# A change to a kernel

A Trainium2 kernel in raw Bass. Each change is traced through the code before it is run; then its result is given, and at the end why.

## The inputs

From the reference program:

~~~python
kernel_name = 'mk_flamingo_gated_d1_seqx_r4_157ac0'
~~~

The reference program's inputs, by name, type and shape:

~~~text
x: float32 [32, 128, 512]
ctx_2048: float32 [32, 128, 512]
g_xattn: float32 [1]
g_ffn: float32 [1]
L0_xattn_Wq: float32 [512, 512]
L0_xattn_bq: float32 [512]
L0_xattn_Wk: float32 [512, 512]
L0_xattn_bk: float32 [512]
L0_xattn_Wv: float32 [512, 512]
L0_xattn_bv: float32 [512]
L0_xattn_Wo: float32 [512, 512]
L0_xattn_bo: float32 [512]
L0_ffn_weight: float32 [512, 512]
L0_ffn_bias: float32 [512]
L0_ffn_x_tensor_scale: float32 []
~~~

## The kernel

This version passes the check below. Parts that the changes do not touch are left out, as marked.

~~~python
from contextlib import ExitStack
import concourse.bass as bass
from concourse import mybir
F32 = mybir.dt.float32
F32R = mybir.dt.float32r
BF16 = mybir.dt.bfloat16
I32 = mybir.dt.int32
ALU = mybir.AluOpType
ACT = mybir.ActivationFunctionType
AX_X = mybir.AxisListType.X
UNROLL = 4
EPS = 1e-5
EXPONENT = 0x7F800000
F8_MAX, F4_MAX = 448.0, 6.0
MASKED = -1e30
class Tile:
    def __init__(self, n, k):
        self.n, self.k = n, k
    def __sub__(self, d):
        return Tile(self.n, self.k - d)
    def __add__(self, d):
        return Tile(self.n, self.k + d)
    def done(self, each=1, ring=1):
        at = (self.k // ring + 1) * each
        return at if self.n is None else self.n * (UNROLL // ring * each) + at
    def link(self, each, j):
        return self.done(each) - (each - j)
    def index(self):
        return self.k if self.n is None else self.n * UNROLL + self.k
def build(nc, x, ctx_in, g_xattn, g_ffn, Wq, bq, Wk, bk, Wv, bv, Wo, bo, Wf, bf, x_scale, out):
    NT, P, D = x.shape
    H, HD = 16, 32
    KC = D // P
    QD = 32
    NQ = P // QD
    NPI = 4
    PAIR = 2 * H
    BLK = 16
    NB = D // BLK
    LAST = NT + 2
    LOOP0 = 6
    LOOPS = (NT - 2 - LOOP0) // UNROLL
    LOOP1 = LOOP0 + UNROLL * LOOPS
    LN, QS = 5, 8
    T0 = Tile(None, 0)
    def valid(t):
        return t.n is not None or 0 <= t.k < NT
    def wait(eng, sem, t, each=1, ring=1):
        if valid(t):
            eng.wait_ge(sem, t.done(each, ring))
    with ExitStack() as stack:
        def sb(name, shape, dt=F32):
            return stack.enter_context(nc.sbuf_tensor(name, shape, dt))
        def sem(name):
            return stack.enter_context(nc.semaphore(name))
# ... lines 56 to 64 left out
        bvB = sb("bvB", [P, D])
        gbo = sb("gbo", [P, D])
        gbf = sb("gbf", [P, D])
        braw = sb("braw", [P, 2, D])
        half = sb("half", [P, 1])
        g2 = sb("g2", [P, 2])
        tg = sb("tg", [P, 2])
# ... lines 72 to 82 left out
        QA = sb("QA", [P, 2, D])
        KA = sb("KA", [P, D])
        KBD = sb("KBD", [P, NQ, D])
        vN = sb("vN", [P, 2, D])
        v_dram = nc.dram_tensor("v_scratch", [2, P, D], F32, kind="Internal").ap()
        VV = sb("VV", [P, 2, D])
# ... lines 89 to 91 left out
        PT = sb("PT", [P, D])
        PBD = sb("PBD", [P, NQ, D])
# ... lines 94 to 111 left out
        ln2 = sb("ln2", [P, 16])
        blk = sb("blk", [P, 8, NB])
        bhi = [oTh, oTl]
        wraw = [sb("wraw0", [P, KC, D]), sb("wraw1", [P, KC, D]), KBD, PBD]
        wraw.append(wraw[0])
        wblk = braw[:, :, :].rearrange("p a (i b) -> p (a i) b", b=KC * NB)
        banks = [stack.enter_context(nc.psum_tensor(f"bank{b}", [P, D], F32)) for b in range(8)]
        b_Wo, b_cT, b_Q, b_K, b_V, b_S, b_PV, b_oT = banks
        b_xT, b_F = b_oT, b_K
        b_dT = b_cT[:, 0:D // 2].bitcast(BF16)
        W_BANK = [0, 1, 2, 3, 4, 5, 6, 0, 5, 6, 0, 5, 0, 6, 0, 6]
        def bank_free(m):
            return max([n + 1 for n in range(m) if W_BANK[n] == W_BANK[m]], default=0)
        x_in = [sem("x_in0"), sem("x_in1")]
        c_in = [sem("c_in0"), sem("c_in1")]
        v_out = [sem("v_out0"), sem("v_out1")]
        v_in = [sem("v_in0"), sem("v_in1")]
        stored = [sem("stored0"), sem("stored1")]
        const_in, w_in, wz = sem("const_in"), [sem(f"w_in{i}") for i in range(5)], sem("wz")
        set_pool, set_dve, set_act, set_pe = sem("set_pool"), sem("set_dve"), sem("set_act"), sem("set_pe")
        set_hi, set_lo, wq_dve, wq_pool = sem("set_hi"), sem("set_lo"), sem("wq_dve"), sem("wq_pool")
        set_wf, kbd_zero, pbd_zero = sem("set_wf"), sem("kbd_zero"), sem("pbd_zero")
        ln1_dve, ln1_ag, ln1_pow, xhat_ok, xb_ok = sem("ln1_dve"), sem("ln1_ag"), sem("ln1_pow"), sem("xhat_ok"), sem("xb_ok")
        xT_mm, xT_hi, xT_lo = sem("xT_mm"), sem("xT_hi"), sem("xT_lo")
        cT_mm, cT_hi, cT_lo = sem("cT_mm"), sem("cT_hi"), sem("cT_lo")
        Q_mm, K_mm, V_mm = sem("Q_mm"), sem("K_mm"), sem("V_mm")
        QA_ok, KA_ok, KBD_ok, vN_ok, vraw_ok = sem("QA_ok"), sem("KA_ok"), sem("KBD_ok"), sem("vN_ok"), sem("vraw_ok")
# ... lines 139 to 141 left out
        Wo_mm, x1_ok, x1b_ok = sem("Wo_mm"), sem("x1_ok"), sem("x1b_ok")
# ... lines 143 to 146 left out
        fs_ok, out_ok = sem("fs_ok"), sem("out_ok")
        def blocks(ap):
            return ap.rearrange("p (b k) -> p b k", k=BLK)
        def per_block(ap, nb=NB):
            return ap.unsqueeze(2).to_broadcast([P, nb, BLK])
        def groups(ap):
            return ap.rearrange("p (b g) -> p b g", g=PAIR)
        def per_group(ap):
            return ap.unsqueeze(2).to_broadcast([P, H, PAIR])
        def by_head(ap):
            return ap.rearrange("p (h d) -> p h d", d=HD)
        def by_token(ap):
            return ap.rearrange("p (v h) -> p h v", h=H)
        def steps(eng, step, setup=()):
            for s in range(LOOP0):
                step(Tile(None, s))
                if s < len(setup):
                    setup[s]()
            with eng.Fori(0, LOOPS) as n:
                for u in range(UNROLL):
                    step(Tile(n, LOOP0 + u))
            for s in range(LOOP1, LAST + 1):
                step(Tile(None, s))
        block = stack.enter_context(nc.Block())
        @block.sync
        def _(sp):
            def load_w(i, w):
                sp.dma_start(wraw[i][:, :, :], w.rearrange("(a p) k -> p a k", p=P)).then_inc(w_in[i], 16)
            def dram_row(t):
                return t.index() if t.n is None else sp.snap(t.index())
            def load_x(t):
                src = x[dram_row(t), :, :]
                wait(sp, xhat_ok, t - 2)
                wait(sp, xb_ok, t - 2)
                sp.dma_start(xin[:, t.k % 2, :], src).then_inc(x_in[t.k % 2], 16)
            def load_c(t):
                src = ctx_in[dram_row(t), :, :]
                wait(sp, cT_mm, t - 2)
                sp.dma_start(cin[:, t.k % 2, :], src).then_inc(c_in[t.k % 2], 16)
            load_x(T0)
            load_w(0, Wq)
            load_c(T0)
            load_w(1, Wk)
            load_w(2, Wv)
            load_x(T0 + 1)
            load_c(T0 + 1)
            load_w(3, Wo)
            sp.wait_ge(set_pe, KC)
            load_w(4, Wf)
            def step(s):
                if valid(s + 2):
                    load_x(s + 2)
                if valid(s):
                    wait(sp, PV_mm, s - 2)
                if valid(s + 2):
                    load_c(s + 2)
                t = s
                if valid(t):
                    slot = t.k % 2
                    wait(sp, v_in[slot], t - 2, 16, 2)
                    sp.wait_ge(vN_ok, t.done())
                    sp.dma_start(v_dram[slot], vN[:, slot, :]).then_inc(v_out[slot], 16)
                    sp.wait_ge(v_out[slot], t.done(16, 2))
                    sp.dma_start(VV[:, slot, :].rearrange("p (q d) -> p q d", d=HD),
                                 v_dram[slot].rearrange("(q m) (g d) -> (m g) q d", m=2 * NQ, g=H))\
                        .then_inc(v_in[slot], 16)
                t = s - 3
                if valid(t):
                    dst = out[dram_row(t), :, :]
                    sp.wait_ge(out_ok, t.done())
                    sp.dma_start(dst, obuf[:, t.k % 2, :]).then_inc(stored[t.k % 2], 16)
            steps(sp, step)
            for slot in range(2):
                sp.wait_ge(stored[slot], 16 * (NT // 2))
        @block.gpsimd
        def _(pool):
# ... lines 223 to 228 left out
            pool.tensor_copy(ident16[:, :], ident[:, :]).then_inc(set_pool, 1)
            def first_rsqrt(t, stats, chain, signal):
                pool.wait_ge(chain, t.link(LN, 2))
                pool.tensor_tensor(stats[:, 9:10], stats[:, 8:9], half[:, :], ALU.pow).then_inc(signal, 1)
            def residual(t):
                wait(pool, x1_ok, t - 4)
                if t.n is None and t.k == 0:
                    pool.wait_ge(set_dve, 2)
                pool.tensor_tensor(xb[:, t.k % 4, :], xin[:, t.k % 2, :], gbo[:, :], ALU.add).then_inc(xb_ok, 1)
            def wait_normalise(t):
                pool.wait_ge(ln1_dve, t.done(LN))
                wait(pool, xT_mm, t - 2)
            def normalise(t):
                pool.tensor_scalar(xhat[:, t.k % 2, :], xin[:, t.k % 2, :], ln1[:, 11:12], ln1[:, 12:13],
                                   ALU.add, ALU.mult).then_inc(xhat_ok, 1)
            def step(s):
                t = s + 1
                if valid(t):
                    first_rsqrt(t, ln1, ln1_dve, ln1_pow)
                    residual(t)
                    wait_normalise(t)
                t = s - 3
                if valid(t):
                    pool.wait_ge(sq_ok, t.done())
                    wait(pool, xdq_ok, t - 1)
                    pool.tensor_tensor(rq[:, :], sq[:, :], cq[:, :], ALU.subtract).then_inc(rq_ok, 1)
                t = s + 1
                if valid(t):
                    normalise(t)
                t = s - 1
                if valid(t):
                    pool.wait_ge(rec_ok, t.done())
                    wait(pool, PT_ok, t - 1)
                    pool.tensor_tensor(groups(pn[:, :]), groups(pe_[:, :]), per_group(srec[:, :]),
                                       ALU.mult).then_inc(pn_ok, 1)
                t = s - 2
                if valid(t):
                    first_rsqrt(t, ln2, ln2_dve, ln2_pow)
                    wait(pool, out_ok, t - 2)
                    pool.tensor_tensor(x1b[:, t.k % 2, :], x1[:, :], gbf[:, :], ALU.add).then_inc(x1b_ok, 1)
                t = s
                if valid(t):
                    pool.wait_ge(vraw_ok, t.done())
                    if t.n is None and t.k == 0:
                        pool.wait_ge(const_in, 16 * 8)
                    pool.tensor_tensor(vN[:, t.k % 2, :], vN[:, t.k % 2, :], bvB[:, :], ALU.add).then_inc(vN_ok, 1)
                t = s - 3
                if valid(t):
                    pool.wait_ge(fs_ok, t.done())
                    wait(pool, stored[t.k % 2], t - 2, 16, 2)
                    pool.tensor_tensor(obuf[:, t.k % 2, :], fs[:, :], x1b[:, t.k % 2, :], ALU.add)\
                        .then_inc(out_ok, 1)
                t = s - 2
                if valid(t):
                    pool.wait_ge(blk_ok, t.done(QS))
                    wait(pool, sq_ok, t - 1)
                    pool.tensor_tensor(blocks(yq[:, :]), blocks(xh2[:, :]), per_block(blk[:, 7, :]),
                                       ALU.mult).then_inc(y_ok, 1)
                t = s + 1
                if valid(t):
                    low_ctx(t)
            def low_ctx(t):
                pool.wait_ge(cT_hi, t.done(2))
                pool.tensor_tensor(cTl[:, :], cTf[:, :], cTh[:, :].bitcast(F32), ALU.subtract).then_inc(cT_lo, 1)
            def behind_step0():
                pool.wait_ge(set_pe, 4 * KC)
                pool.memset(PBD[:, :, :], 0.0).then_inc(pbd_zero, 1)
                pool.wait_ge(wq_dve, 2)
                pool.partition_all_reduce(wst[:, 1:2], wst[:, 0:1], P, bass.bass_isa.ReduceOp.max)\
                    .then_inc(wq_pool, 1)
            first_rsqrt(T0, ln1, ln1_dve, ln1_pow)
            wait_normalise(T0)
            normalise(T0)
            residual(T0)
            low_ctx(T0)
            pool.wait_ge(set_pe, 3 * KC)
            pool.memset(KBD[:, :, :], 0.0).then_inc(kbd_zero, 1)
            steps(pool, step, [behind_step0])
        @block.scalar
        def _(act):
            for b, src in enumerate((bq, bk)):
                act.dma_start(braw[0:QD + 1:QD, b, :], src.unsqueeze(0).to_broadcast([2, D])).then_inc(const_in, 16)
            for dst, src, n in ((g2[:, 0:1], g_xattn, 1), (g2[:, 1:2], g_ffn, 1), (gbo[:, :], bo, D),
                                (gbf[:, :], bf, D), (bvB[:, :], bv, D)):
                act.dma_start(dst, src.unsqueeze(0).to_broadcast([P, n])).then_inc(const_in, 16)
            act.dma_start(ts[:, :], x_scale.to_broadcast([P, 1])).then_inc(const_in, 16)
            def high(i):
                for k in range(KC):
                    m = KC * i + k
                    act.wait_ge(set_pe, m + 1)
                    act.activation(WTh[i][:, k, :], banks[W_BANK[m]][:, :], ACT.Copy).then_inc(set_hi, 1)
            def high_x(t):
                act.wait_ge(xT_mm, t.done())
                wait(act, Q_mm, t - 1)
                act.activation(xTh[:, :], b_xT[:, :], ACT.Copy).then_inc(xT_hi, 1)
            def high_ctx(t):
                act.wait_ge(cT_mm, t.done())
                wait(act, V_mm, t - 1)
                act.activation(cTh[:, :], b_cT[:, :], ACT.Copy).then_inc(cT_hi, 1)
                wait(act, cT_lo, t - 1)
                act.activation(cTf[:, :], b_cT[:, :], ACT.Copy).then_inc(cT_hi, 1)
            def weight_f():
                for part in range(2):
                    act.wait_ge(set_pe, 4 * KC + part + 1)
                    act.activation(WfT[:, 2 * part:2 * part + 2, :].rearrange("p a n -> p (a n)"),
                                   b_Wo[:, :].bitcast(BF16), ACT.Copy).then_inc(set_wf, 1)
            def step(s):
                t = s - 2
                if valid(t):
                    act.wait_ge(oT_mm, t.done())
                    wait(act, Wo_mm, t - 1)
                    act.activation(oTh[:, :], b_oT[:, :], ACT.Copy).then_inc(oT_hi, 1)
                t = s - 1
                if valid(t):
                    act.wait_ge(sx_ok, t.done())
                    wait(act, pn_ok, t - 1)
                    act.activation(pe_[:, :], sx[:, :], ACT.Exp).then_inc(exp_ok, 1)
                t = s - 3
                if valid(t):
                    act.wait_ge(dT_mm, t.done())
                    wait(act, F_mm, t - 1)
                    act.activation(xdT[:, :], b_dT, ACT.Copy).then_inc(xdT_ok, 1)
                if valid(s + 1):
                    high_x(s + 1)
                t = s - 1
                if valid(t):
                    act.wait_ge(PT_ok, t.done())
                    wait(act, PV_mm, t - 1)
                    if t.n is None and t.k == 0:
                        act.wait_ge(pbd_zero, 1)
                    for c in range(NQ):
                        q = slice(QD * c, QD * c + QD)
                        last = act.activation(PBD[q, c, :], PT[q, :], ACT.Copy)
                    last.then_inc(PBD_ok, 1)
                t = s - 2
                if valid(t):
                    act.wait_ge(ln2_std, t.done())
                    wait(act, y_ok, t - 1)
                    act.activation(xh2[:, :], x1[:, :], ACT.Identity, bias=ln2[:, 11:12],
                                   scale=ln2[:, 12:13]).then_inc(xh2_ok, 1)
                t = s
                if valid(t):
                    act.wait_ge(V_mm, t.done())
                    wait(act, v_out[t.k % 2], t - 2, 16, 2)
                    act.activation(vN[:, t.k % 2, :], b_V[:, :], ACT.Copy).then_inc(vraw_ok, 1)
                t = s - 3
                if valid(t):
                    act.wait_ge(F_mm, t.done())
                    wait(act, out_ok, t - 1)
                    act.activation(fs[:, :], b_F[:, :], ACT.Copy, scale=oscale[:, :]).then_inc(fs_ok, 1)
                if valid(s + 1):
                    high_ctx(s + 1)
                t = s
                if valid(t):
                    act.wait_ge(KA_ok, t.done())
                    wait(act, S_mm, t - 1)
                    if t.n is None and t.k == 0:
                        act.wait_ge(kbd_zero, 1)
                    for j in range(NQ):
                        q = slice(QD * j, QD * j + QD)
                        last = act.activation(KBD[q, j, :], KA[q, :], ACT.Copy)
                    last.then_inc(KBD_ok, 1)
            high(0)
            act.wait_ge(const_in, 16 * 8)
            act.activation(tg[:, :], g2[:, :], ACT.Tanh).then_inc(set_act, 1)
            act.wait_ge(set_dve, 1)
            for b in range(2):
                act.activation(bias[b][0:1, :], braw[0:1, b, :], ACT.Copy).then_inc(set_act, 1)
                act.activation(bhi[b][QD:QD + 1, :], braw[QD:QD + 1, b, :], ACT.Copy).then_inc(set_act, 1)
            high_x(T0)
            high(1)
            high_ctx(T0)
            high(2)
            steps(act, step, [lambda: high(3), lambda: None, weight_f])
        @block.vector
        def _(dve):
            made = [0]
            def chain(ins):
                made[0] += 1
                ins.then_inc(wz, 1)
                dve.wait_ge(wz, made[0])
            def link(ins, signal, t, each, j):
                ins.then_inc(signal, 1)
                dve.wait_ge(signal, t.link(each, j))
            for z in (maskA[:, :], maskB[:, :]):
                dve.memset(z, 0.0)
# ... lines 415 to 417 left out
            for row, r in ((0, 0), (QD, 1)):
                dve.memset(maskA[row:row + 1, :].rearrange("p (c r h) -> p c r h", r=2, h=H)[:, :, r, :], 1.0)
                last = dve.memset(maskB[row:row + 1, :].rearrange("p (b r g) -> p b r g", r=2, g=H)[:, :, 1 - r, :],
                                  MASKED)
            last.then_inc(set_dve, 1)
            def biases():
                dve.wait_ge(set_act, 1)
                dve.tensor_scalar(gbf[:, :], gbf[:, :], tg[:, 1:2], None, ALU.mult)
                dve.tensor_scalar(gbo[:, :], gbo[:, :], tg[:, 0:1], None, ALU.mult).then_inc(set_dve, 1)
                for b in range(2):
                    dve.wait_ge(set_act, 3 + 2 * b)
                    dve.tensor_tensor(bias[b][QD:QD + 1, :], braw[QD:QD + 1, b, :], bhi[b][QD:QD + 1, :].bitcast(F32),
                                      ALU.subtract).then_inc(set_dve, 1)
                chain(dve.tensor_scalar(k6[:, 1:2], ts[:, :], F4_MAX, None, ALU.mult))
                chain(dve.reciprocal(k6[:, 0:1], k6[:, 1:2]))
            def low(i):
                for k in range(KC):
                    m = KC * i + k
                    dve.wait_ge(set_hi, m + 1)
                    dve.tensor_tensor(WTl[i][:, k, :], banks[W_BANK[m]][:, :], WTh[i][:, k, :].bitcast(F32),
                                      ALU.subtract).then_inc(set_lo, 1)
            wf = wraw[4][:, :, :].rearrange("p a k -> p (a k)")
            wy = wraw[1][:, :, :].rearrange("p a k -> p (a k)")
            wdq = wf.bitcast(BF16)[:, 0:KC * D]
            def wb(i):
                return wblk[:, i, :]
            def weight_scales():
                dve.wait_ge(w_in[4], 16)
                chain(dve.tensor_reduce(wb(0), blocks(wf), AX_X, ALU.max, apply_absolute_value=True))
                dve.tensor_reduce(wst[:, 0:1], wb(0), AX_X, ALU.max).then_inc(wq_dve, 2)
                dve.wait_ge(wq_pool, 1)
                chain(dve.tensor_scalar(wst[:, 2:3], wst[:, 1:2], 1.0 / (F8_MAX * F4_MAX), None, ALU.mult))
                chain(dve.tensor_scalar(wst[:, 3:4], wst[:, 2:3], F4_MAX, None, ALU.mult))
                chain(dve.reciprocal(wst[:, 4:5], wst[:, 3:4]))
                chain(dve.tensor_tensor(wst[:, 5:6], wst[:, 2:3], ts[:, :], ALU.mult))
                chain(dve.tensor_tensor(oscale[:, :], wst[:, 5:6], tg[:, 1:2], ALU.mult))
                chain(dve.tensor_scalar(wb(1), wb(0), wst[:, 4:5], F8_MAX, ALU.mult, ALU.min))
                chain(dve.tensor_scalar(wb(2).bitcast(I32), wb(1).bitcast(I32), EXPONENT, None, ALU.bitwise_and))
                chain(dve.tensor_scalar(wb(3), wb(2), 2.0 ** -6, 1.5 * 2.0 ** 20, ALU.max, ALU.mult))
                chain(dve.tensor_tensor(wb(4), wb(1), wb(3), ALU.add))
                chain(dve.tensor_tensor(wb(5), wb(4), wb(3), ALU.subtract))
                chain(dve.tensor_scalar(wb(6), wb(5), 2.0 ** -9, wst[:, 2:3], ALU.max, ALU.mult))
                chain(dve.reciprocal(wb(7), wb(6)))
            def weight_values():
                nw = KC * NB
                chain(dve.tensor_tensor(blocks(wy), blocks(wf), per_block(wb(7), nw), ALU.mult))
                chain(dve.tensor_scalar(wf.bitcast(I32), wy.bitcast(I32), EXPONENT, None, ALU.bitwise_and))
                chain(dve.tensor_scalar(wf, wf, 1.0, 1.5 * 2.0 ** 22, ALU.max, ALU.mult))
                chain(dve.scalar_tensor_tensor(out=wy, in0=wy, scalar=-F4_MAX, in1=wf, op0=ALU.max, op1=ALU.add))
                chain(dve.tensor_tensor(wy, wy, wf, ALU.subtract))
                dve.scalar_tensor_tensor(out=blocks(wdq), in0=blocks(wy), scalar=F4_MAX, in1=per_block(wb(5), nw),
                                         op0=ALU.min, op1=ALU.mult).then_inc(wq_dve, 1)
            def aggregate(t, w, links, ag):
                dve.wait_ge(links, t.link(LN, 1))
                dve.memset(w[:, 14:15], 0.0)
                dve.bn_aggr(w[:, 6:8], w[:, 0:6]).then_inc(ag, 1)
            def variance(t, w, links, ag):
                dve.wait_ge(ag, t.done())
                dve.tensor_scalar(w[:, 8:9], w[:, 7:8], EPS, None, ALU.add).then_inc(links, 1)
            def newton(t, w, links, power, mean):
                dve.wait_ge(power, t.done())
                dve.scalar_tensor_tensor(out=w[:, 10:11], in0=w[:, 9:10], scalar=w[:, 8:9], in1=w[:, 9:10],
                                         op0=ALU.mult, op1=ALU.mult).then_inc(links, 1)
                mean()
                dve.wait_ge(links, t.link(LN, 3))
                link(dve.tensor_scalar(w[:, 13:14], w[:, 10:11], -0.5, 1.5, ALU.mult, ALU.add), links, t, LN, 4)
                dve.tensor_tensor(w[:, 12:13], w[:, 9:10], w[:, 13:14], ALU.mult).then_inc(links, 1)
            def ln1_stats(t):
                dve.wait_ge(x_in[t.k % 2], t.done(16, 2))
                wait(dve, xhat_ok, t - 1)
                dve.bn_stats(ln1[:, 0:6], xin[:, t.k % 2, :]).then_inc(ln1_dve, 1)
            def ln1_aggregate(t):
                aggregate(t, ln1, ln1_dve, ln1_ag)
            def ln1_variance(t):
                variance(t, ln1, ln1_dve, ln1_ag)
            def ln1_scale(t):
                newton(t, ln1, ln1_dve, ln1_pow,
                       lambda: dve.tensor_scalar(ln1[:, 11:12], ln1[:, 6:7], -1.0, None, ALU.mult))
            def low_x(t):
                dve.wait_ge(xT_hi, t.done())
                wait(dve, Q_mm, t - 1)
                dve.tensor_tensor(xTl[:, :], b_xT[:, :], xTh[:, :].bitcast(F32), ALU.subtract).then_inc(xT_lo, 1)
            def step(s):
                t = s - 2
                if valid(t):
# ... lines 503 to 579 left out
                if valid(t):
                    dve.wait_ge(x1_ok, t.done())
                    dve.bn_stats(ln2[:, 0:6], x1[:, :]).then_inc(ln2_dve, 1)
                    aggregate(t, ln2, ln2_dve, ln2_ag)
# ... lines 584 to 587 left out
                if valid(t):
                    newton(t, ln2, ln2_dve, ln2_pow,
                           lambda: dve.scalar_tensor_tensor(out=ln2[:, 15:16], in0=ln2[:, 6:7], scalar=-1.0,
                                                            in1=ln2[:, 9:10], op0=ALU.mult, op1=ALU.mult))
                    dve.tensor_tensor(ln2[:, 11:12], ln2[:, 15:16], ln2[:, 13:14], ALU.mult).then_inc(ln2_std, 1)
                t = s - 2
                if valid(t):
                    def b(i):
                        return blk[:, i, :]
# ... lines 597 to 606 left out
                    link(dve.tensor_scalar(b(6), b(5), 2.0 ** -9, ts[:, :], ALU.max, ALU.mult), blk_ok, t, QS, 7)
                    wait(dve, y_ok, t - 1)
                    dve.reciprocal(b(7), b(6)).then_inc(blk_ok, 1)
            ln1_stats(T0)
            ln1_aggregate(T0)
            ln1_variance(T0)
            low(0)
            ln1_scale(T0)
            biases()
            low_x(T0)
            low(1)
            low(2)
            def behind_step0():
                low(3)
                weight_scales()
            steps(dve, step, [behind_step0, weight_values])
        @block.tensor
        def _(pe):
            def weight(i):
                pe.wait_ge(w_in[i], 16)
                for k in range(KC):
                    m = KC * i + k
                    if bank_free(m):
                        pe.wait_ge(set_lo, bank_free(m))
                    for a in range(KC):
                        last = pe.transpose(banks[W_BANK[m]][:, P * a:P * a + P], wraw[i][:, a, P * k:P * k + P],
                                            ident[:, :])
                    last.then_inc(set_pe, 1)
            def weight_f():
                wdq = wraw[4][:, :, :].rearrange("p a k -> p (a k)").bitcast(BF16)[:, 0:KC * D]\
                    .rearrange("p (a k) -> p a k", a=KC)
                pe.wait_ge(wq_dve, 3)
                pe.wait_ge(x1_ok, T0.done())
                for part in range(2):
                    if part:
                        pe.wait_ge(set_wf, 1)
                    for k in range(2):
                        for a in range(KC):
                            at, row = D * k + P * a, P * (2 * part + k)
                            last = pe.transpose(b_Wo[:, :].bitcast(BF16)[:, at:at + P], wdq[:, a, row:row + P],
                                                ident16[:, :])
                    last.then_inc(set_pe, 1)
            def transpose_x(t):
                pe.wait_ge(xhat_ok, t.done())
                if valid(t - 3):
                    pe.wait_ge(oT_lo, (t - 3).done())
                else:
                    wait(pe, xT_lo, t - 1)
                for k in range(KC):
                    last = pe.transpose(b_xT[:, P * k:P * k + P], xhat[:, t.k % 2, P * k:P * k + P], ident[:, :])
                last.then_inc(xT_mm, 1)
            def transpose_ctx(t):
                pe.wait_ge(c_in[t.k % 2], t.done(16, 2))
                if valid(t - 4):
                    pe.wait_ge(xdT_ok, (t - 4).done())
                elif valid(t - 1):
                    pe.wait_ge(cT_hi, (t - 1).done(2))
                else:
                    pe.wait_ge(set_lo, 2)
                for k in range(KC):
                    last = pe.transpose(b_cT[:, P * k:P * k + P], cin[:, t.k % 2, P * k:P * k + P], ident[:, :])
                last.then_inc(cT_mm, 1)
            def project(bank, hi, lo, i, signal, b=None):
                if b is not None:
                    pe.matmul(bank[:, :], onesR[:, :], b[:, :], start=True, stop=False)
                for k in range(KC):
                    h_, l_ = hi[:, P * k:P * k + P], lo[:, P * k:P * k + P]
                    pe.matmul(bank[:, :], h_, WTh[i][:, k, :], start=(b is None and k == 0), stop=False)
                    pe.matmul(bank[:, :], h_, WTl[i][:, k, :], start=False, stop=False)
                    last = pe.matmul(bank[:, :], l_, WTh[i][:, k, :], start=False, stop=(k == KC - 1))
                last.then_inc(signal, 1)
            def step(s):
                t = s
                if valid(t):
                    if t.n is None and t.k == 0:
                        pe.wait_ge(set_dve, 4)
                        pe.wait_ge(set_act, 5)
                        pe.wait_ge(set_lo, KC)
                    pe.wait_ge(xT_lo, t.done())
                    wait(pe, QA_ok, t - 1)
                    project(b_Q, xTh, xTl, 0, Q_mm, bias[0])
                t = s - 1
                if valid(t):
# ... lines 690 to 693 left out
                    else:
                        pe.wait_ge(set_dve, 1)
                        pe.wait_ge(set_lo, 3 * KC)
                    pe.matmul(b_S[:, :], maskA[:, :], maskB[:, :], start=True, stop=False, skip_group_check=True)
                    for pair in range(NPI * NQ):
                        pi, c = pair // NQ, pair % NQ
                        cols = slice(PAIR * pair, PAIR * pair + PAIR)
                        last = pe.matmul(b_S[QD * c:QD * c + QD, P * pi:P * pi + P], QA[:, t.k % 2, cols],
                                         KBD[:, :, cols], start=False, stop=(pair == NPI * NQ - 1),
                                         skip_group_check=True)
                    last.then_inc(S_mm, 1)
                t = s - 2
                if valid(t):
# ... lines 707 to 711 left out
                    for k in range(KC):
                        last = pe.transpose(b_oT[:, P * k:P * k + P], oN[:, P * k:P * k + P], ident[:, :])
                    last.then_inc(oT_mm, 1)
                t = s
                if valid(t):
                    if t.n is None and t.k == 0:
                        pe.wait_ge(set_lo, 2 * KC)
                    pe.wait_ge(cT_lo, t.done())
                    if valid(t - 4):
                        pe.wait_ge(fs_ok, (t - 4).done())
                    else:
                        wait(pe, KA_ok, t - 1)
                    project(b_K, cTh, cTl, 1, K_mm, bias[1])
                t = s - 2
                if valid(t):
                    pe.wait_ge(oT_lo, t.done())
                    if t.n is None and t.k == 0:
                        pe.wait_ge(set_lo, 4 * KC)
                    elif t.n is None and t.k == 1:
                        pe.wait_ge(set_wf, 2)
                    else:
                        pe.wait_ge(x1_ok, (t - 1).done())
                    project(b_Wo, oTh, oTl, 3, Wo_mm)
                t = s - 3
                if valid(t):
# ... lines 737 to 740 left out
                        pe.wait_ge(xdT_ok, (t - 1).done())
                    for k in range(KC):
                        last = pe.transpose(b_dT[:, P * k:P * k + P], xdq[:, P * k:P * k + P], ident16[:, :])
                    last.then_inc(dT_mm, 1)
                if valid(s + 1):
                    transpose_x(s + 1)
                t = s
                if valid(t):
                    if t.n is None and t.k == 0:
                        pe.wait_ge(set_lo, 3 * KC)
                    wait(pe, vraw_ok, t - 1)
                    project(b_V, cTh, cTl, 2, V_mm)
                t = s - 3
                if valid(t):
                    pe.wait_ge(xdT_ok, t.done())
                    if valid(t + 3):
                        pe.wait_ge(KA_ok, (t + 3).done())
                    else:
                        pe.wait_ge(fs_ok, (t - 1).done())
                    for k in range(KC):
                        last = pe.matmul(b_F[:, :], xdT[:, P * k:P * k + P], WfT[:, k, :], start=(k == 0),
                                         stop=(k == KC - 1))
                    last.then_inc(F_mm, 1)
                if valid(s + 1):
                    transpose_ctx(s + 1)
                t = s - 1
                if valid(t):
# ... lines 768 to 773 left out
                    for pi in range(NPI):
                        for j in range(NQ):
                            q, b = NPI * j + pi, NQ * pi + j
                            last = pe.matmul(b_PV[QD * j:QD * j + QD, P * pi:P * pi + P],
                                             VV[:, t.k % 2, HD * q:HD * q + HD], PBD[:, :, PAIR * b:PAIR * b + PAIR],
                                             start=(pi == 0), stop=True, skip_group_check=True)
                    last.then_inc(PV_mm, 1)
            pe.wait_ge(set_pool, 4)
            weight(0)
            transpose_x(T0)
            weight(1)
            transpose_ctx(T0)
            weight(2)
            steps(pe, step, [lambda: weight(3), lambda: None, weight_f])
_INS = ["x", "ctx_2048", "g_xattn", "g_ffn", "L0_xattn_Wq", "L0_xattn_bq", "L0_xattn_Wk", "L0_xattn_bk",
        "L0_xattn_Wv", "L0_xattn_bv", "L0_xattn_Wo", "L0_xattn_bo", "L0_ffn_weight", "L0_ffn_bias",
        "L0_ffn_x_tensor_scale"]
def kernel(**inputs):
    import numpy as _np
    import concourse.bacc as _bacc
# ... lines 794 to 797 left out
    for name in _INS:
# ... lines 799 to 802 left out
        args.append(nc.dram_tensor(f"in_{name}", a.shape, _mybir.dt.from_np(a.dtype), kind="ExternalInput").ap())
    shape = arrays["in_x"].shape
    args.append(nc.dram_tensor("out", shape, _mybir.dt.from_np(_np.dtype("float32")), kind="ExternalOutput").ap())
# ... lines 806 to 809 left out
~~~

## The check

Each version is built for the chip and then run in the instruction-level simulator with its race detector on. The run must end, and the outputs must be finite and agree with the reference within bounds. A version can fail by a data race, a semaphore race, a deadlock, NaN or inf, wrong values, a read of memory that it has not written, or a refusal by the build. The simulator fills memory that was never written with NaN and refuses most reads of bytes that still belong to an earlier tile.

## Change 1, to the kernel above

~~~diff
--- before.py
+++ after.py
@@ -115,9 +115,15 @@
         wraw = [sb("wraw0", [P, KC, D]), sb("wraw1", [P, KC, D]), KBD, PBD]
         wraw.append(wraw[0])
         wblk = braw[:, :, :].rearrange("p a (i b) -> p (a i) b", b=KC * NB)
+        wf = wraw[4][:, :, :].rearrange("p a k -> p (a k)")
+        wy = wraw[1][:, :, :].rearrange("p a k -> p (a k)")
+        wdq = wf.bitcast(BF16)[:, 0:KC * D]
+        def wb(i):
+            return wblk[:, i, :]
         banks = [stack.enter_context(nc.psum_tensor(f"bank{b}", [P, D], F32)) for b in range(8)]
         b_Wo, b_cT, b_Q, b_K, b_V, b_S, b_PV, b_oT = banks
         b_xT, b_F = b_oT, b_K
+        WF_BANK = [b_K, b_Wo]
         b_dT = b_cT[:, 0:D // 2].bitcast(BF16)
         W_BANK = [0, 1, 2, 3, 4, 5, 6, 0, 5, 6, 0, 5, 0, 6, 0, 6]
         def bank_free(m):
@@ -127,7 +133,8 @@
         v_out = [sem("v_out0"), sem("v_out1")]
         v_in = [sem("v_in0"), sem("v_in1")]
         stored = [sem("stored0"), sem("stored1")]
-        const_in, w_in, wz = sem("const_in"), [sem(f"w_in{i}") for i in range(5)], sem("wz")
+        const_in, gbo_in, bv_in, gbf_in = sem("const_in"), sem("gbo_in"), sem("bv_in"), sem("gbf_in")
+        w_in, wz = [sem(f"w_in{i}") for i in range(5)], sem("wz")
         set_pool, set_dve, set_act, set_pe = sem("set_pool"), sem("set_dve"), sem("set_act"), sem("set_pe")
         set_hi, set_lo, wq_dve, wq_pool = sem("set_hi"), sem("set_lo"), sem("wq_dve"), sem("wq_pool")
         set_wf, kbd_zero, pbd_zero = sem("set_wf"), sem("kbd_zero"), sem("pbd_zero")
@@ -183,14 +190,19 @@
                 src = ctx_in[dram_row(t), :, :]
                 wait(sp, cT_mm, t - 2)
                 sp.dma_start(cin[:, t.k % 2, :], src).then_inc(c_in[t.k % 2], 16)
+            def load_rows(dst, src, signal):
+                sp.dma_start(dst[:, :], src.unsqueeze(0).to_broadcast([P, D])).then_inc(signal, 16)
             load_x(T0)
             load_w(0, Wq)
             load_c(T0)
             load_w(1, Wk)
             load_w(2, Wv)
+            load_rows(gbo, bo, gbo_in)
             load_x(T0 + 1)
+            load_rows(bvB, bv, bv_in)
             load_c(T0 + 1)
             load_w(3, Wo)
+            load_rows(gbf, bf, gbf_in)
             sp.wait_ge(set_pe, KC)
             load_w(4, Wf)
             def step(s):
@@ -233,7 +245,7 @@
             def residual(t):
                 wait(pool, x1_ok, t - 4)
                 if t.n is None and t.k == 0:
-                    pool.wait_ge(set_dve, 2)
+                    pool.wait_ge(set_dve, 4)
                 pool.tensor_tensor(xb[:, t.k % 4, :], xin[:, t.k % 2, :], gbo[:, :], ALU.add).then_inc(xb_ok, 1)
             def wait_normalise(t):
                 pool.wait_ge(ln1_dve, t.done(LN))
@@ -265,12 +277,14 @@
                 if valid(t):
                     first_rsqrt(t, ln2, ln2_dve, ln2_pow)
                     wait(pool, out_ok, t - 2)
+                    if t.n is None and t.k == 0:
+                        pool.wait_ge(set_dve, 5)
                     pool.tensor_tensor(x1b[:, t.k % 2, :], x1[:, :], gbf[:, :], ALU.add).then_inc(x1b_ok, 1)
                 t = s
                 if valid(t):
                     pool.wait_ge(vraw_ok, t.done())
                     if t.n is None and t.k == 0:
-                        pool.wait_ge(const_in, 16 * 8)
+                        pool.wait_ge(bv_in, 16)
                     pool.tensor_tensor(vN[:, t.k % 2, :], vN[:, t.k % 2, :], bvB[:, :], ALU.add).then_inc(vN_ok, 1)
                 t = s - 3
                 if valid(t):
@@ -296,11 +310,13 @@
                 pool.wait_ge(wq_dve, 2)
                 pool.partition_all_reduce(wst[:, 1:2], wst[:, 0:1], P, bass.bass_isa.ReduceOp.max)\
                     .then_inc(wq_pool, 1)
+                pool.wait_ge(wq_dve, 3)
+                pool.tensor_tensor(blocks(wy), blocks(wf), per_block(wb(7), KC * NB), ALU.mult).then_inc(wq_pool, 1)
             first_rsqrt(T0, ln1, ln1_dve, ln1_pow)
             wait_normalise(T0)
             normalise(T0)
+            low_ctx(T0)
             residual(T0)
-            low_ctx(T0)
             pool.wait_ge(set_pe, 3 * KC)
             pool.memset(KBD[:, :, :], 0.0).then_inc(kbd_zero, 1)
             steps(pool, step, [behind_step0])
@@ -308,9 +324,8 @@
         def _(act):
             for b, src in enumerate((bq, bk)):
                 act.dma_start(braw[0:QD + 1:QD, b, :], src.unsqueeze(0).to_broadcast([2, D])).then_inc(const_in, 16)
-            for dst, src, n in ((g2[:, 0:1], g_xattn, 1), (g2[:, 1:2], g_ffn, 1), (gbo[:, :], bo, D),
-                                (gbf[:, :], bf, D), (bvB[:, :], bv, D)):
-                act.dma_start(dst, src.unsqueeze(0).to_broadcast([P, n])).then_inc(const_in, 16)
+            for dst, src in ((g2[:, 0:1], g_xattn), (g2[:, 1:2], g_ffn)):
+                act.dma_start(dst, src.unsqueeze(0).to_broadcast([P, 1])).then_inc(const_in, 16)
             act.dma_start(ts[:, :], x_scale.to_broadcast([P, 1])).then_inc(const_in, 16)
             def high(i):
                 for k in range(KC):
@@ -328,10 +343,10 @@
                 wait(act, cT_lo, t - 1)
                 act.activation(cTf[:, :], b_cT[:, :], ACT.Copy).then_inc(cT_hi, 1)
             def weight_f():
-                for part in range(2):
+                for part, bank in enumerate(WF_BANK):
                     act.wait_ge(set_pe, 4 * KC + part + 1)
                     act.activation(WfT[:, 2 * part:2 * part + 2, :].rearrange("p a n -> p (a n)"),
-                                   b_Wo[:, :].bitcast(BF16), ACT.Copy).then_inc(set_wf, 1)
+                                   bank[:, :].bitcast(BF16), ACT.Copy).then_inc(set_wf, 1)
             def step(s):
                 t = s - 2
                 if valid(t):
@@ -350,6 +365,8 @@
                     act.activation(xdT[:, :], b_dT, ACT.Copy).then_inc(xdT_ok, 1)
                 if valid(s + 1):
                     high_x(s + 1)
+                if s.n is None and s.k == 3:
+                    weight_f()
                 t = s - 1
                 if valid(t):
                     act.wait_ge(PT_ok, t.done())
@@ -388,18 +405,18 @@
                         q = slice(QD * j, QD * j + QD)
                         last = act.activation(KBD[q, j, :], KA[q, :], ACT.Copy)
                     last.then_inc(KBD_ok, 1)
+            high_x(T0)
             high(0)
-            act.wait_ge(const_in, 16 * 8)
+            act.wait_ge(const_in, 16 * 5)
             act.activation(tg[:, :], g2[:, :], ACT.Tanh).then_inc(set_act, 1)
             act.wait_ge(set_dve, 1)
             for b in range(2):
                 act.activation(bias[b][0:1, :], braw[0:1, b, :], ACT.Copy).then_inc(set_act, 1)
                 act.activation(bhi[b][QD:QD + 1, :], braw[QD:QD + 1, b, :], ACT.Copy).then_inc(set_act, 1)
-            high_x(T0)
             high(1)
             high_ctx(T0)
             high(2)
-            steps(act, step, [lambda: high(3), lambda: None, weight_f])
+            steps(act, step, [lambda: high(3)])
         @block.vector
         def _(dve):
             made = [0]
@@ -421,26 +438,22 @@
                                   MASKED)
             last.then_inc(set_dve, 1)
             def biases():
-                dve.wait_ge(set_act, 1)
-                dve.tensor_scalar(gbf[:, :], gbf[:, :], tg[:, 1:2], None, ALU.mult)
-                dve.tensor_scalar(gbo[:, :], gbo[:, :], tg[:, 0:1], None, ALU.mult).then_inc(set_dve, 1)
                 for b in range(2):
                     dve.wait_ge(set_act, 3 + 2 * b)
                     dve.tensor_tensor(bias[b][QD:QD + 1, :], braw[QD:QD + 1, b, :], bhi[b][QD:QD + 1, :].bitcast(F32),
                                       ALU.subtract).then_inc(set_dve, 1)
                 chain(dve.tensor_scalar(k6[:, 1:2], ts[:, :], F4_MAX, None, ALU.mult))
                 chain(dve.reciprocal(k6[:, 0:1], k6[:, 1:2]))
+            def gated(bias_rows, landed, gate):
+                dve.wait_ge(landed, 16)
+                dve.wait_ge(set_act, 1)
+                dve.tensor_scalar(bias_rows[:, :], bias_rows[:, :], gate, None, ALU.mult).then_inc(set_dve, 1)
             def low(i):
                 for k in range(KC):
                     m = KC * i + k
                     dve.wait_ge(set_hi, m + 1)
                     dve.tensor_tensor(WTl[i][:, k, :], banks[W_BANK[m]][:, :], WTh[i][:, k, :].bitcast(F32),
                                       ALU.subtract).then_inc(set_lo, 1)
-            wf = wraw[4][:, :, :].rearrange("p a k -> p (a k)")
-            wy = wraw[1][:, :, :].rearrange("p a k -> p (a k)")
-            wdq = wf.bitcast(BF16)[:, 0:KC * D]
-            def wb(i):
-                return wblk[:, i, :]
             def weight_scales():
                 dve.wait_ge(w_in[4], 16)
                 chain(dve.tensor_reduce(wb(0), blocks(wf), AX_X, ALU.max, apply_absolute_value=True))
@@ -457,15 +470,15 @@
                 chain(dve.tensor_tensor(wb(4), wb(1), wb(3), ALU.add))
                 chain(dve.tensor_tensor(wb(5), wb(4), wb(3), ALU.subtract))
                 chain(dve.tensor_scalar(wb(6), wb(5), 2.0 ** -9, wst[:, 2:3], ALU.max, ALU.mult))
-                chain(dve.reciprocal(wb(7), wb(6)))
+                dve.reciprocal(wb(7), wb(6)).then_inc(wq_dve, 1)
             def weight_values():
-                nw = KC * NB
-                chain(dve.tensor_tensor(blocks(wy), blocks(wf), per_block(wb(7), nw), ALU.mult))
+                dve.wait_ge(wq_pool, 2)
                 chain(dve.tensor_scalar(wf.bitcast(I32), wy.bitcast(I32), EXPONENT, None, ALU.bitwise_and))
                 chain(dve.tensor_scalar(wf, wf, 1.0, 1.5 * 2.0 ** 22, ALU.max, ALU.mult))
                 chain(dve.scalar_tensor_tensor(out=wy, in0=wy, scalar=-F4_MAX, in1=wf, op0=ALU.max, op1=ALU.add))
+            def weight_values_out():
                 chain(dve.tensor_tensor(wy, wy, wf, ALU.subtract))
-                dve.scalar_tensor_tensor(out=blocks(wdq), in0=blocks(wy), scalar=F4_MAX, in1=per_block(wb(5), nw),
+                dve.scalar_tensor_tensor(out=blocks(wdq), in0=blocks(wy), scalar=F4_MAX, in1=per_block(wb(5), KC * NB),
                                          op0=ALU.min, op1=ALU.mult).then_inc(wq_dve, 1)
             def aggregate(t, w, links, ag):
                 dve.wait_ge(links, t.link(LN, 1))
@@ -610,16 +623,18 @@
             ln1_stats(T0)
             ln1_aggregate(T0)
             ln1_variance(T0)
+            ln1_scale(T0)
+            low_x(T0)
             low(0)
-            ln1_scale(T0)
             biases()
-            low_x(T0)
             low(1)
+            gated(gbo, gbo_in, tg[:, 0:1])
             low(2)
             def behind_step0():
                 low(3)
+                gated(gbf, gbf_in, tg[:, 1:2])
                 weight_scales()
-            steps(dve, step, [behind_step0, weight_values])
+            steps(dve, step, [behind_step0, weight_values, weight_values_out])
         @block.tensor
         def _(pe):
             def weight(i):
@@ -633,17 +648,17 @@
                                             ident[:, :])
                     last.then_inc(set_pe, 1)
             def weight_f():
-                wdq = wraw[4][:, :, :].rearrange("p a k -> p (a k)").bitcast(BF16)[:, 0:KC * D]\
-                    .rearrange("p (a k) -> p a k", a=KC)
-                pe.wait_ge(wq_dve, 3)
-                pe.wait_ge(x1_ok, T0.done())
-                for part in range(2):
-                    if part:
-                        pe.wait_ge(set_wf, 1)
+                rows = wdq.rearrange("p (a k) -> p a k", a=KC)
+                pe.wait_ge(wq_dve, 4)
+                for part, bank in enumerate(WF_BANK):
+                    if part == 0:
+                        pe.wait_ge(KA_ok, 4)
+                    else:
+                        pe.wait_ge(x1_ok, 2)
                     for k in range(2):
                         for a in range(KC):
                             at, row = D * k + P * a, P * (2 * part + k)
-                            last = pe.transpose(b_Wo[:, :].bitcast(BF16)[:, at:at + P], wdq[:, a, row:row + P],
+                            last = pe.transpose(bank[:, :].bitcast(BF16)[:, at:at + P], rows[:, a, row:row + P],
                                                 ident16[:, :])
                     last.then_inc(set_pe, 1)
             def transpose_x(t):
@@ -679,7 +694,7 @@
                 t = s
                 if valid(t):
                     if t.n is None and t.k == 0:
-                        pe.wait_ge(set_dve, 4)
+                        pe.wait_ge(set_dve, 3)
                         pe.wait_ge(set_act, 5)
                         pe.wait_ge(set_lo, KC)
                     pe.wait_ge(xT_lo, t.done())
@@ -715,6 +730,8 @@
                 t = s
                 if valid(t):
                     if t.n is None and t.k == 0:
+                        weight(1)
+                        transpose_ctx(t)
                         pe.wait_ge(set_lo, 2 * KC)
                     pe.wait_ge(cT_lo, t.done())
                     if valid(t - 4):
@@ -722,12 +739,14 @@
                     else:
                         wait(pe, KA_ok, t - 1)
                     project(b_K, cTh, cTl, 1, K_mm, bias[1])
+                    if t.n is None and t.k == 0:
+                        weight(2)
                 t = s - 2
                 if valid(t):
                     pe.wait_ge(oT_lo, t.done())
                     if t.n is None and t.k == 0:
                         pe.wait_ge(set_lo, 4 * KC)
-                    elif t.n is None and t.k == 1:
+                    elif t.n is None and t.k == 2:
                         pe.wait_ge(set_wf, 2)
                     else:
                         pe.wait_ge(x1_ok, (t - 1).done())
@@ -744,6 +763,8 @@
                     last.then_inc(dT_mm, 1)
                 if valid(s + 1):
                     transpose_x(s + 1)
+                if s.n is None and s.k == 3:
+                    weight_f()
                 t = s
                 if valid(t):
                     if t.n is None and t.k == 0:
@@ -753,6 +774,8 @@
                 t = s - 3
                 if valid(t):
                     pe.wait_ge(xdT_ok, t.done())
+                    if t.n is None and t.k == 0:
+                        pe.wait_ge(set_wf, 2)
                     if valid(t + 3):
                         pe.wait_ge(KA_ok, (t + 3).done())
                     else:
@@ -779,12 +802,9 @@
                                              start=(pi == 0), stop=True, skip_group_check=True)
                     last.then_inc(PV_mm, 1)
             pe.wait_ge(set_pool, 4)
+            transpose_x(T0)
             weight(0)
-            transpose_x(T0)
-            weight(1)
-            transpose_ctx(T0)
-            weight(2)
-            steps(pe, step, [lambda: weight(3), lambda: None, weight_f])
+            steps(pe, step, [lambda: weight(3)])
 _INS = ["x", "ctx_2048", "g_xattn", "g_ffn", "L0_xattn_Wq", "L0_xattn_bq", "L0_xattn_Wk", "L0_xattn_bk",
         "L0_xattn_Wv", "L0_xattn_bv", "L0_xattn_Wo", "L0_xattn_bo", "L0_ffn_weight", "L0_ffn_bias",
         "L0_ffn_x_tensor_scale"]
~~~

### Trace

1. Hunks in order.
- `wf`, `wy`, `wdq`, `wb` move to build scope; `WF_BANK = [b_K, b_Wo]` is new.
- Semaphores `gbo_in`, `bv_in`, `gbf_in` are new.
- SP loads `gbo`, `bvB`, `gbf`; ACT no longer does.
- Pool: `residual` waits `set_dve` 4, the first `x1b` waits 5, the first `vN` waits `bv_in`; it gains the `wy` multiply; `low_ctx(T0)` goes before `residual(T0)`.
- ACT: `const_in` threshold is 16 * 5, `high_x(T0)` is first, `weight_f` sits in step 3 over two banks.
- DVE: `gated` is split out, startup is reordered, `weight_values` is cut in two.
- PE: `transpose_x(T0)` is first, `weight(1)`, `transpose_ctx(0)` and `weight(2)` move into step 0, `weight_f` into step 3, and waits on `set_wf` change.

2. Constants. ACT issues 2 bias rows, 2 gates and `ts`, five DMAs, so `const_in` ends at 80, equal to the wait. The DMA page counts data as landed only at the full sum, and 80 is the full sum. Each new row semaphore belongs to one DMA and is awaited at 16. `bvB` is first read by Pool after `bv_in` 16. `gbo` and `gbf` are read by DVE after their own 16 plus `set_act` 1, which covers `tg`.

3. Count of `set_dve`: masks 1, `biases` 2 and 3, `gated(gbo)` 4, `gated(gbf)` 5, all on DVE. Pool's 4 before `xin + gbo` and 5 before `x1 + gbf` match. PE's 3 before Q(0) covers both bias remainder rows.

4. Does startup form a circle? PE: `transpose_x(T0)` needs `xhat_ok` 1. DVE runs stats, aggregate, variance and `ln1_scale`; Pool runs `first_rsqrt(T0)` and `normalise(T0)`. None needs a weight. ACT `high_x(T0)` then feeds DVE `low_x(T0)`. PE `weight(0)` fills banks 0 to 3 without a wait, followed by ACT `high(0)` and DVE `low(0)`. ACT needs `set_dve` 1, raised at the masks, then makes `set_act` 5; `biases` makes `set_dve` 3. Q(0) has all it needs: `set_lo` 4, `set_act` 5, `set_dve` 3, `xT_lo` 1. No circle so far.

5. PE step 0 continues with `weight(1)`: m = 4..7, banks 4, 5, 6, 0. Only m = 7 has a prior user, m = 0, so it waits `set_lo` 1. ACT reached `high(1)` already, and DVE reaches `low(1)` after `biases`. `transpose_ctx(0)` writes bank 1 after `set_lo` 2. ACT `high_ctx(T0)` raises `cT_hi` to 2, and Pool's `low_ctx(T0)` comes ahead of the `set_dve` 4 wait. K(0) into bank 3 needs `set_lo` 8 and `cT_lo` 1; bank 3 was evacuated at 4. Both arrive.

6. `weight(2)`, m = 8..11, banks 5, 6, 0, 5, waits 6, 7, 8, 9. DVE passes `gated(gbo)`: SP issued that load before any blocking wait, so `gbo_in` arrives. Then `low(2)` meets ACT `high(2)`, and the 9 arrives. Pool's `residual(T0)` passes on 4, then `set_pe` 12 lets it clear `KBD`, which is `wraw[2]`, already transposed. ACT's KBD(0) waits `kbd_zero`. V(0) in bank 4 needs `set_lo` 12, produced before DVE step 0. Startup drains.

7. `weight(3)` follows PE step 0: m = 12..15 wait 11, 10, 13, 14. ACT `high(3)` and DVE `low(3)` both follow their step 0. S(1-1) in step 1 waits 12, which covers m = 11 in bank 5. The guards of bank 6 before PV are left out (lines 768 to 773); they belong to unchanged code, and `weight(3)` keeps its place.

8. Pool's new multiply: `blocks(wy)` from `blocks(wf)` and `wb(7)`, all SBUF fp32, shape [128, 128, 16], no PSUM. `wq_dve`: the reduce adds 2, the reciprocal makes 3, the final store 4. Pool waits 3, so `wb(7)` is complete; DVE itself had waited `w_in[4]`, so `wf` has landed. Overwriting `wraw[1]` is safe since Pool waited `set_pe` 16. DVE waits `wq_pool` 2 before it overwrites `wf` or reads `wy`. Is there a mutual wait? Pool waits for 2, DVE for `wq_pool` 1, Pool for 3, DVE for 2 only after step 1: strictly alternating. Dropping `chain` from the reciprocal leaves no DVE reader of `wb(7)`.

9. The split after `wy` max/add: both operands of the subtract were chained on `wz`, and step 2 of DVE lies between. `wraw0` and `wraw1` have no printed user there; part of that step is left out. `wb(5)` stays intact in `braw`, whose ACT readers ended before `set_act` 5.

10. PE `weight_f` in step 3. Part 0 writes bank 3: K(3) was issued earlier in the step and `KA_ok` 4 means tile 3 was evacuated. Part 1 writes bank 0: Wo(1) is earlier in the step, and `x1_ok` 2 means it was read. Each part writes 8 blocks of 128 bf16, the whole 1024-wide row, with aligned even runs, as the PSUM page wants. ACT reads `bank` after `set_pe` 17 and 18. F(0) into bank 3 waits `set_wf` 2; Wo(2) into bank 0, t.k == 2, waits `set_wf` 2, and PE itself passed `x1_ok` 2. Wo(1) falls to `else`, `x1_ok` 1. No bank overlap remains. Step 3 is in the static prologue, since `LOOP0 = 6`, so both `s.k == 3` tests fire once.

11. Does step 3 deadlock? PE holds V(3), F(0), ctx(4) and PV(2) behind KA(3), x1(1) and `wq_dve` 4. The last follows DVE step 2, which uses earlier outputs. ACT issues oTh(1), exp(2), xdT(0) and xTh(4) before blocking in `weight_f`; PE issued the producers oT(1), dT(0), transpose_x(4) before its own. ACT's xh2(1) is behind the block; the DVE consumer is the printed tail of its step, past x1(1). KA's spot is in lines 503 to 579, left out, but those lie before that tail. PT(2) needs exp(2), DVE and Pool pn(2), which Pool reaches before its `fs_ok` and `vraw_ok` waits. No printed dependency closes a circle.

12. ACT `fs` reads `oscale`, chained before `wq_dve` 3, hence behind F(0). `xin` slot reuse still waits `xhat_ok` and `xb_ok`, so moving `residual(T0)` costs only time.

13. Forecast: a pass. The riskiest new access is the transpose of Wf into `b_K`, closed by `pe.wait_ge(KA_ok, 4)` before it and `pe.wait_ge(set_wf, 2)` before F(0). The residual doubt is the unseen order inside DVE's step, where a hang would arise.

Verdict before the run: it passes the check (chance of passing: 87 in 100).

### Result

The version passed the check.

## Why change 1 passed

A near version deadlocked:

~~~text
DeadlockException: Deadlock detected!
simulate(): machine quiescent with 17 timeline(s) still parked — deadlock:
  core 0 I-1266: parked on SemWait { wait: SyncWait { sync_type: semaphore, id: 124, ant_name: Some("set_hi"), wait_mode: sem_ge_imm, wait_value: Some(9), wait_reg: None }, receive_overhead_ns: 7 }
  core 0 I-2588: parked on SemWait { wait: SyncWait { sync_type: semaphore, id: 134, ant_name: Some("xhat_ok"), wait_mode: sem_ge_imm, wait_value: Some(2), wait_reg: None }, receive_overhead_ns: 12 }
[cut]
~~~

From that version to this one:

~~~diff
--- before.py
+++ after.py
@@ -740,4 +740,6 @@
                         wait(pe, KA_ok, t - 1)
                     project(b_K, cTh, cTl, 1, K_mm, bias[1])
+                    if t.n is None and t.k == 0:
+                        weight(2)
                 t = s - 2
                 if valid(t):
@@ -767,5 +769,4 @@
                 if valid(t):
                     if t.n is None and t.k == 0:
-                        weight(2)
                         pe.wait_ge(set_lo, 3 * KC)
                     wait(pe, vraw_ok, t - 1)
~~~

The easiest place to break is the start-up order on the tensor queue. In step 0, `transpose_x(s + 1)` waits `xhat_ok` 2. Pool makes that count in `normalise(t)` of its own step 0, behind the prologue line `pool.wait_ge(set_pe, 3 * KC)`, that is 12. `weight(0)`, `weight(1)` and `weight(2)` raise `set_pe` by 4 each, so 12 needs all of `weight(2)`. This version issues `weight(2)` right after `project(b_K, cTh, cTl, 1, K_mm, bias[1])`, ahead of `transpose_x(s + 1)`. Its bank waits of 6, 7, 8 and 9 on `set_lo` are met without Pool's step 0.

The near version issued `weight(2)` only after `transpose_x(s + 1)`. `set_pe` then stays at 8 and Pool stays in its prologue. The message fits: one instruction is parked on `xhat_ok` 2, which is the wait in `transpose_x`. The other is parked on `set_hi` 9, the first wait of `low(2)`, whose producer `high(2)` needs `set_pe` 9. The Pool wait itself is not in the printed part of the message; it follows from the code. The rule comes from the code: each queue runs in order, and a wait must not precede the work its producer needs.

On a chip. No chip run of this version is shown, and a pass in the simulator leaves that open.

The trace in hindsight. The forecast was right. Step 6 decided it: "then `set_pe` 12 lets it clear `KBD`", after `weight(2)`. It did not say that `transpose_x(1)` waits `xhat_ok` 2 behind that same Pool wait, so the risk was closed by order without being named; step 13 ranked the Wf transposes as riskiest instead. Step 4 is false in "`weight(0)` fills banks 0 to 3 without a wait": `pe.wait_ge(w_in[i], 16)` stands there; only the bank wait is absent. Step 11 is inexact in "the DVE consumer is the printed tail of its step": no printed DVE line reads `xh2`, whose only printed reader is Pool's `blocks(xh2[:, :])` multiply; a DVE reader could only stand in left-out lines. The bank counts in steps 5 to 7 recount correctly. Steps 7, 9 and 11 rested partly on left-out lines; the pass settles the hang doubt of step 13 in the simulator.

To carry over. When set-up work moves into a pipeline step, check every wait now ahead of it on that queue: follow each to its producer, through the producer's prologue, and confirm that the prologue does not need the moved work.
